# Layer-norm front end `normalize_all`: centring moved from GpSimd to the Vector engine, with statistics, centring and low-half work interleaved in groups of four tiles

A Trainium2 kernel in raw Bass, reviewed for correctness before it was run.

## The reference

~~~python
import numpy as np
import jax
import jax.numpy as jnp
def _softmax(x, axis=-1):
    return jax.nn.softmax(x, axis=axis)
def _gelu(x):
    return jax.nn.gelu(x, approximate=True)
def _silu(x):
    return jax.nn.silu(x)
def _sigmoid(x):
    return jax.nn.sigmoid(x)
def _layernorm(x, axis=-1, eps=1e-05):
    m = jnp.mean(x, axis=axis, keepdims=True)
    v = jnp.var(x, axis=axis, keepdims=True)
    return (x - m) / jnp.sqrt(v + eps)
def _scatter_add(tgt, idx, src, axis=0):
    return tgt.at[idx].add(src)
def _segment_sum(src, seg, n):
    return jax.ops.segment_sum(src, seg, n)
kernel_name = 'mk_xattn_ffn_d2_seqx_r4_4a14dd'
def setup_inputs(seed: int=0):
    np.random.seed(seed)
    _w = jnp.asarray
    def _rec_inputs():
        import jax
        import jax.numpy as jnp
        _rk = jax.random.key(seed)
        x = -0.0003929 + 0.9999 * jax.random.normal(jax.random.fold_in(_rk, 1), (8, 256, 512), jnp.float32)
        _lenS = 256 - jax.random.randint(jax.random.fold_in(_rk, 7), (8,), 0, max(1, 256 // 4) + 1, jnp.int32)
        _lenS2 = 256 - jax.random.randint(jax.random.fold_in(_rk, 8), (8,), 0, max(1, 256 // 4) + 1, jnp.int32)
        _ctx_1024P = jax.random.normal(jax.random.fold_in(_rk, 11), (8, 16, 256), jnp.float32)
        _ctx_1024c = jax.random.dirichlet(jax.random.fold_in(_rk, 511), 0.3 * jnp.ones((16,), jnp.float32), (8, 256))
        _ctx_1024t = jnp.einsum('bsk,bkd->bsd', _ctx_1024c, _ctx_1024P)
        _ctx_1024t = _ctx_1024t * jax.lax.rsqrt(jnp.mean(jnp.square(_ctx_1024t)) + 1e-12) * 0.953939
        ctx_1024 = 0.000227908 + 0.99994 * (_ctx_1024t + 0.3 * jax.random.normal(jax.random.fold_in(_rk, 611), (8, 256, 256), jnp.float32))
        _validS = jnp.arange(256)[None, :] < _lenS[:, None]
        _validS2 = jnp.arange(256)[None, :] < _lenS2[:, None]
        _causal = jnp.tril(jnp.ones((256, 256), dtype=bool))
        mask_BxS2_bf1 = jnp.ones((8, 256), dtype=bool)
        return (x, ctx_1024, mask_BxS2_bf1)
    x, ctx_1024, mask_BxS2_bf1 = _rec_inputs()
    def _L0_xattn_setup():
        import jax, jax.numpy as jnp
        import numpy as np
        EPS = 1e-05
        def rmsnorm(x, g, eps=EPS):
            var = jnp.mean(jnp.square(x), axis=-1, keepdims=True)
            return x * jax.lax.rsqrt(var + eps) * g
        key = jax.random.key(seed)
        ks = jax.random.split(key, 8)
        B, Sq, Skv = (2, 1024, 128)
        dim, cdim, H, D = (512, 256, 16, 128)
        inner = H * D
        s = lambda f: 1.0 / np.sqrt(f)
        return {'hidden_states': jax.random.normal(ks[0], (B, Sq, dim), jnp.float32), 'encoder_hidden_states': jax.random.normal(ks[1], (B, Skv, cdim), jnp.float32), 'Wq': jax.random.normal(ks[2], (dim, inner), jnp.float32) * s(dim), 'Wk': jax.random.normal(ks[3], (cdim, inner), jnp.float32) * s(cdim), 'Wv': jax.random.normal(ks[4], (cdim, inner), jnp.float32) * s(cdim), 'Wo': jax.random.normal(ks[5], (inner, dim), jnp.float32) * s(inner), 'gq': jnp.ones((D,), jnp.float32), 'gk': jnp.ones((D,), jnp.float32)}
    _L0_xattn_all = _L0_xattn_setup()
    _L0_xattn_in = {k: v for k, v in _L0_xattn_all.items() if k in ('Wq', 'Wk', 'Wv', 'Wo', 'gq', 'gk')}
    del _L0_xattn_all
    def _L0_ffn_setup():
        import jax, jax.numpy as jnp
        import numpy as np
        D_MODEL = 512
        HIDDEN = 4 * D_MODEL
        B, S = (2, 1024)
        def bit_linear(x, w, b):
            gamma_x = jnp.clip(jnp.max(jnp.abs(x), axis=-1, keepdims=True), 1e-05, None)
            scale_x = 127.0 / gamma_x
            x_dq = jnp.clip(jnp.round(x * scale_x), -128.0, 127.0) / scale_x
            x_ste = x + jax.lax.stop_gradient(x_dq - x)
            gamma_w = jnp.clip(jnp.mean(jnp.abs(w)), 1e-05, None)
            w_dq = jnp.clip(jnp.round(w / gamma_w), -1.0, 1.0) * gamma_w
            w_ste = w + jax.lax.stop_gradient(w_dq - w)
            return jnp.einsum('bsd,hd->bsh', x_ste, w_ste) + b
        key = jax.random.key(seed)
        ks = jax.random.split(key, 7)
        std = 0.02
        return {'x': jax.random.normal(ks[0], (B, S, D_MODEL), dtype=jnp.float32), 'gate_w': jax.random.normal(ks[1], (HIDDEN, D_MODEL), dtype=jnp.float32) * std, 'gate_b': jnp.zeros((HIDDEN,), dtype=jnp.float32), 'val_w': jax.random.normal(ks[2], (HIDDEN, D_MODEL), dtype=jnp.float32) * std, 'val_b': jnp.zeros((HIDDEN,), dtype=jnp.float32), 'out_w': jax.random.normal(ks[3], (D_MODEL, HIDDEN), dtype=jnp.float32) * std, 'out_b': jnp.zeros((D_MODEL,), dtype=jnp.float32)}
    _L0_ffn_all = _L0_ffn_setup()
    _L0_ffn_in = {k: v for k, v in _L0_ffn_all.items() if k in ('gate_w', 'gate_b', 'val_w', 'val_b', 'out_w', 'out_b')}
    del _L0_ffn_all
    def _L1_xattn_setup():
        import jax, jax.numpy as jnp
        import numpy as np
        N_HEADS = 16
        N_KV_HEADS = 8
        HEAD_DIM = 128
        D_TEXT = 512
        D_VISION = 256
        GROUPS = N_HEADS // N_KV_HEADS
        key = jax.random.key(seed)
        ks = jax.random.split(key, 6)
        B, T_text, T_vis = (4, 512, 144)
        text_hidden = jax.random.normal(ks[0], (B, T_text, D_TEXT), dtype=jnp.float32)
        vision_tokens = jax.random.normal(ks[1], (B, T_vis, D_VISION), dtype=jnp.float32)
        vision_mask = jnp.ones((B, T_vis), dtype=bool)
        s = 0.02
        Wq = jax.random.normal(ks[2], (D_TEXT, N_HEADS * HEAD_DIM), dtype=jnp.float32) * s
        Wk = jax.random.normal(ks[3], (D_VISION, N_KV_HEADS * HEAD_DIM), dtype=jnp.float32) * s
        Wv = jax.random.normal(ks[4], (D_VISION, N_KV_HEADS * HEAD_DIM), dtype=jnp.float32) * s
        Wo = jax.random.normal(ks[5], (N_HEADS * HEAD_DIM, D_TEXT), dtype=jnp.float32) * s
        return {'text_hidden': text_hidden, 'vision_tokens': vision_tokens, 'vision_mask': vision_mask, 'Wq': Wq, 'Wk': Wk, 'Wv': Wv, 'Wo': Wo}
    _L1_xattn_all = _L1_xattn_setup()
    _L1_xattn_in = {k: v for k, v in _L1_xattn_all.items() if k in ('Wq', 'Wk', 'Wv', 'Wo')}
    del _L1_xattn_all
    def _L1_ffn_setup():
        import jax, jax.numpy as jnp
        import numpy as np
        HIDDEN = 512
        INTER = 1376
        LUT_SIZE = 16
        def _ghost_linear(x, idx, lut):
            w = lut[idx]
            return jnp.einsum('bsh,oh->bso', x, w)
        key = jax.random.key(seed)
        k_x, k_lut, k_g, k_u, k_d = jax.random.split(key, 5)
        x = jax.random.normal(k_x, (2, 1024, HIDDEN), dtype=jnp.float32)
        lut = jax.random.normal(k_lut, (LUT_SIZE,), dtype=jnp.float32) * 0.02
        gate_idx = jax.random.randint(k_g, (INTER, HIDDEN), 0, LUT_SIZE, dtype=jnp.int32)
        up_idx = jax.random.randint(k_u, (INTER, HIDDEN), 0, LUT_SIZE, dtype=jnp.int32)
        down_idx = jax.random.randint(k_d, (HIDDEN, INTER), 0, LUT_SIZE, dtype=jnp.int32)
        return {'x': x, 'lut': lut, 'gate_idx': gate_idx, 'up_idx': up_idx, 'down_idx': down_idx}
    _L1_ffn_all = _L1_ffn_setup()
    _L1_ffn_in = {k: v for k, v in _L1_ffn_all.items() if k in ('lut', 'gate_idx', 'up_idx', 'down_idx')}
    del _L1_ffn_all
    return {'x': x, 'ctx_1024': ctx_1024, 'mask_BxS2_bf1': mask_BxS2_bf1, 'L0_xattn_Wq': _L0_xattn_in['Wq'], 'L0_xattn_Wk': _L0_xattn_in['Wk'], 'L0_xattn_Wv': _L0_xattn_in['Wv'], 'L0_xattn_Wo': _L0_xattn_in['Wo'], 'L0_xattn_gq': _L0_xattn_in['gq'], 'L0_xattn_gk': _L0_xattn_in['gk'], 'L0_ffn_gate_w': _L0_ffn_in['gate_w'], 'L0_ffn_gate_b': _L0_ffn_in['gate_b'], 'L0_ffn_val_w': _L0_ffn_in['val_w'], 'L0_ffn_val_b': _L0_ffn_in['val_b'], 'L0_ffn_out_w': _L0_ffn_in['out_w'], 'L0_ffn_out_b': _L0_ffn_in['out_b'], 'L1_xattn_Wq': _L1_xattn_in['Wq'], 'L1_xattn_Wk': _L1_xattn_in['Wk'], 'L1_xattn_Wv': _L1_xattn_in['Wv'], 'L1_xattn_Wo': _L1_xattn_in['Wo'], 'L1_ffn_lut': _L1_ffn_in['lut'], 'L1_ffn_gate_idx': _L1_ffn_in['gate_idx'], 'L1_ffn_up_idx': _L1_ffn_in['up_idx'], 'L1_ffn_down_idx': _L1_ffn_in['down_idx']}
def reference(x, ctx_1024, mask_BxS2_bf1, L0_xattn_Wq, L0_xattn_Wk, L0_xattn_Wv, L0_xattn_Wo, L0_xattn_gq, L0_xattn_gk, L0_ffn_gate_w, L0_ffn_gate_b, L0_ffn_val_w, L0_ffn_val_b, L0_ffn_out_w, L0_ffn_out_b, L1_xattn_Wq, L1_xattn_Wk, L1_xattn_Wv, L1_xattn_Wo, L1_ffn_lut, L1_ffn_gate_idx, L1_ffn_up_idx, L1_ffn_down_idx):
    import jax
    import jax.numpy as jnp
    def _L0_xattn_ref(hidden_states, encoder_hidden_states, Wq, Wk, Wv, Wo, gq, gk):
        import jax, jax.numpy as jnp
        import numpy as np
        EPS = 1e-05
        def rmsnorm(x, g, eps=EPS):
            var = jnp.mean(jnp.square(x), axis=-1, keepdims=True)
            return x * jax.lax.rsqrt(var + eps) * g
        B, Sq, _ = hidden_states.shape
        Skv = encoder_hidden_states.shape[1]
        D = gq.shape[0]
        H = Wq.shape[1] // D
        scale = 1.0 / np.sqrt(D)
        q = (hidden_states @ Wq).reshape(B, Sq, H, D)
        k = (encoder_hidden_states @ Wk).reshape(B, Skv, H, D)
        v = (encoder_hidden_states @ Wv).reshape(B, Skv, H, D)
        q = rmsnorm(q, gq)
        k = rmsnorm(k, gk)
        scores = jnp.einsum('bqhd,bkhd->bhqk', q, k) * scale
        attn = jax.nn.softmax(scores, axis=-1)
        out = jnp.einsum('bhqk,bkhd->bqhd', attn, v)
        out = out.reshape(B, Sq, H * D)
        return out @ Wo
    def _L0_ffn_ref(x, gate_w, gate_b, val_w, val_b, out_w, out_b):
        import jax, jax.numpy as jnp
        import numpy as np
        D_MODEL = 512
        HIDDEN = 4 * D_MODEL
        B, S = (2, 1024)
        def bit_linear(x, w, b):
            gamma_x = jnp.clip(jnp.max(jnp.abs(x), axis=-1, keepdims=True), 1e-05, None)
            scale_x = 127.0 / gamma_x
            x_dq = jnp.clip(jnp.round(x * scale_x), -128.0, 127.0) / scale_x
            x_ste = x + jax.lax.stop_gradient(x_dq - x)
            gamma_w = jnp.clip(jnp.mean(jnp.abs(w)), 1e-05, None)
            w_dq = jnp.clip(jnp.round(w / gamma_w), -1.0, 1.0) * gamma_w
            w_ste = w + jax.lax.stop_gradient(w_dq - w)
            return jnp.einsum('bsd,hd->bsh', x_ste, w_ste) + b
        gate = jax.nn.silu(bit_linear(x, gate_w, gate_b))
        val = bit_linear(x, val_w, val_b)
        return bit_linear(gate * val, out_w, out_b)
    def _L1_xattn_ref(text_hidden, vision_tokens, vision_mask, Wq, Wk, Wv, Wo):
        import jax, jax.numpy as jnp
        import numpy as np
        N_HEADS = 16
        N_KV_HEADS = 8
        HEAD_DIM = 128
        D_TEXT = 512
        D_VISION = 256
        GROUPS = N_HEADS // N_KV_HEADS
        B, T_text, _ = text_hidden.shape
        T_vis = vision_tokens.shape[1]
        scale = jnp.float32(np.sqrt(HEAD_DIM))
        q = (text_hidden @ Wq).reshape(B, T_text, N_HEADS, HEAD_DIM).transpose(0, 2, 1, 3)
        k = (vision_tokens @ Wk).reshape(B, T_vis, N_KV_HEADS, HEAD_DIM).transpose(0, 2, 1, 3)
        v = (vision_tokens @ Wv).reshape(B, T_vis, N_KV_HEADS, HEAD_DIM).transpose(0, 2, 1, 3)
        k = jnp.repeat(k, GROUPS, axis=1)
        v = jnp.repeat(v, GROUPS, axis=1)
        scores = jnp.einsum('bhtd,bhsd->bhts', q, k) / scale
        mask = vision_mask[:, None, None, :]
        scores = jnp.where(mask, scores, -jnp.inf)
        attn = jax.nn.softmax(scores, axis=-1)
        attn = jnp.nan_to_num(attn, nan=0.0)
        out = jnp.einsum('bhts,bhsd->bhtd', attn, v)
        out = out.transpose(0, 2, 1, 3).reshape(B, T_text, N_HEADS * HEAD_DIM)
        return out @ Wo
    def _L1_ffn_ref(x, lut, gate_idx, up_idx, down_idx):
        import jax, jax.numpy as jnp
        import numpy as np
        HIDDEN = 512
        INTER = 1376
        LUT_SIZE = 16
        def _ghost_linear(x, idx, lut):
            w = lut[idx]
            return jnp.einsum('bsh,oh->bso', x, w)
        gate = _ghost_linear(x, gate_idx, lut)
        up = _ghost_linear(x, up_idx, lut)
        h = jax.nn.silu(gate) * up
        return _ghost_linear(h, down_idx, lut)
    x = x + _L0_xattn_ref(_layernorm(x, axis=-1), ctx_1024, L0_xattn_Wq, L0_xattn_Wk, L0_xattn_Wv, L0_xattn_Wo, L0_xattn_gq, L0_xattn_gk)
    x = x + _L0_ffn_ref(_layernorm(x, axis=-1), L0_ffn_gate_w, L0_ffn_gate_b, L0_ffn_val_w, L0_ffn_val_b, L0_ffn_out_w, L0_ffn_out_b)
    x = x + _L1_xattn_ref(_layernorm(x, axis=-1), ctx_1024, mask_BxS2_bf1, L1_xattn_Wq, L1_xattn_Wk, L1_xattn_Wv, L1_xattn_Wo)
    x = x + _L1_ffn_ref(_layernorm(x, axis=-1), L1_ffn_lut, L1_ffn_gate_idx, L1_ffn_up_idx, L1_ffn_down_idx)
    return x
_drawn_inputs = setup_inputs
def setup_inputs(seed=0):
    import zlib
    import numpy as np
    out = dict(_drawn_inputs(seed))
    spreads = {'L0_xattn_gq': (1.0, 0.2),
     'L0_xattn_gk': (1.0, 0.2),
     'L0_ffn_gate_b': (0.0, 0.8),
     'L0_ffn_val_b': (0.0, 0.754),
     'L0_ffn_out_b': (0.0, 0.1)}
    factors = {'L1_xattn_Wq': 8.0, 'L1_xattn_Wk': 8.0}
    for name, (base, spread) in spreads.items():
        noise = np.random.default_rng([zlib.crc32(name.encode()), seed]).standard_normal(out[name].shape)
        drawn = base * np.exp(spread * noise) if base else spread * noise
        out[name] = jnp.asarray(drawn.astype(out[name].dtype))
    for name, factor in factors.items():
        out[name] = (out[name] * factor).astype(out[name].dtype)
    return out
~~~

## The kernel before

This version passed the check below.

Parts that the change does not touch are left out, as marked.

~~~python
from contextlib import ExitStack
import concourse.bass as bass
from concourse import mybir
F32, F16, BF16 = mybir.dt.float32, mybir.dt.float16, mybir.dt.bfloat16
I32, U8 = mybir.dt.int32, mybir.dt.uint8
ALU = mybir.AluOpType
ACT = mybir.ActivationFunctionType
AX = mybir.AxisListType.X
RMAX = bass.bass_isa.ReduceOp.max
RADD = bass.bass_isa.ReduceOp.add
ds = bass.ds
P = 128
T, D = 2048, 512
B, S = 8, 256
C = 256
H = 16
F0 = 2048
F1 = 1376
NT, KD, KC, ST = T // P, D // P, C // P, S // P
HG = 4
NG = H // HG
NB0 = F0 // P
NF = -(-F1 // P)
F1P = NF * P
LUT = 16
EPS = 1e-5
HI, LO = 0, 1
ROUND = 12582912.0
MASKED = 1e30
X_UP = 2.0 ** 10
RMS_UP = 2.0 ** 11
PROB_UP = 2.0 ** 13
TOP = 13
Q_DOWN = 2.0 ** -18
KV_DOWN = 2.0 ** -21
ATT_DOWN = 1.0 / PROB_UP
FFN_DOWN = 2.0 ** -41
class Scope(ExitStack):
# ... lines 39 to 41 left out
    def sb(self, name, shape, dt=F32):
        return self.enter_context(self.nc.sbuf_tensor(f"{self.stage}_{name}", shape, dt))
    def ps(self, name, shape, dt=F32):
        return self.enter_context(self.nc.psum_tensor(f"{self.stage}_{name}", shape, dt))
    def sem(self, name):
        self.sems.append(self.enter_context(self.nc.semaphore(f"{self.stage}_{name}")))
        return self.sems[-1]
    def zero_semaphores(self):
        self.callback(lambda: [self.nc.sync.sem_clear(sem) for sem in self.sems])
def exact_product(pe, out, lhs, rhs, steps, first=True, last=True, parts=((HI, HI), (HI, LO), (LO, HI))):
    passes = [(k, a, b) for k in range(steps) for a, b in parts]
    for n, (k, a, b) in enumerate(passes):
        mm = pe.matmul(out, lhs(a, k), rhs(b, k), start=first and n == 0, stop=last and n == len(passes) - 1)
    return mm
def power_scales(dve, link, scale, inverse, greatest):
# ... lines 57 to 71 left out
def load_inputs(nc, io, g):
    with Scope(nc, "load") as s:
        ctx32 = s.sb("ctx32", [P, KC, T])
        mask8 = s.sb("mask8", [P, T], U8)
# ... lines 76 to 91 left out
        def _(act):
# ... lines 93 to 95 left out
            for k in range(KC):
                nc.scalar.activation(g.cT[:, HI, k, :], ctx32[:, k, :], ACT.Copy,
                                     scale=g.ctx_scale[:, 0:1]).then_inc(s_hi, 1)
        @block.gpsimd
        def _(pool):
            for m in (g.ident32, g.ident16):
                nc.gpsimd.memset(m[:, :], 0.0).then_inc(s_ident, 1)
            nc.gpsimd.memset(g.minus_half[:, :], -0.5)
            pool.wait_ge(s_ident, 2)
            for m in (g.ident32, g.ident16):
                nc.gpsimd.affine_select(out=m[:, :], in_=m[:, :], compare_op=ALU.not_equal, fill=1.0, base=0,
                                        pattern=[[-1, P]], channel_multiplier=1).then_inc(s_ident, 1)
            pool.wait_ge(s_top, 2)
            nc.gpsimd.partition_all_reduce(gall[:, :], top[:, :], P, RMAX).then_inc(s_all, 1)
            pool.wait_ge(s_ident, 4)
        @block.vector
        def _(dve):
            link = Chain(dve, s_dve)
            dve.wait_ge(s_small, 32)
            link(nc.vector.tensor_tensor(g.gain[:, :], gain2[:, 0:1], gain2[:, 1:2], ALU.mult))
            nc.vector.tensor_reduce(top[:, 1:2], g.gain[:, :], AX, ALU.max,
                                    apply_absolute_value=True).then_inc(s_top, 1)
            nc.vector.tensor_scalar(g.mask_add[:, :], mask8[:, :], MASKED, -MASKED, ALU.mult, ALU.add)
            link(nc.vector.tensor_reduce(g.any_valid[:, :], mask8[:, :].rearrange("p (b k) -> p b k", b=B), AX, ALU.max))
            dve.wait_ge(s_ctx, 16)
            nc.vector.tensor_reduce(top[:, 0:1], ctx32[:, :, :].rearrange("p k t -> p (k t)"), AX, ALU.max,
                                    apply_absolute_value=True).then_inc(s_top, 1)
            dve.wait_ge(s_all, 1)
            power_scales(nc.vector, link, g.ctx_scale[:, 0:2], g.ctx_inv[:, 0:2], gall[:, :])
            nc.vector.engine_nop().then_inc(s_scale, 1)
            link(nc.vector.tensor_scalar(g.gain[:, :], g.gain[:, :], g.ctx_scale[:, 1:2], 0.125, ALU.mult, ALU.mult))
            link(nc.vector.tensor_scalar(g.coef0[:, :], g.ctx_inv[:, 1:2], 8.0 / RMS_UP / float(P) ** 0.5, None, ALU.mult))
            for k in range(KC):
                dve.wait_ge(s_hi, k + 1)
                link(nc.vector.scalar_tensor_tensor(out=g.cT[:, LO, k, :], in0=ctx32[:, k, :],
                                                    scalar=g.ctx_scale[:, 0:1], in1=g.cT[:, HI, k, :],
                                                    op0=ALU.mult, op1=ALU.subtract))
def normalize_all(nc, g, xT, stage, prefetch=None, measure=None):
    G = 4
    with Scope(nc, stage) as s:
        stats = s.sb("stats", [P, G, 6])
        mean_var = s.sb("mean_var", [P, NT, 2])
        rstd = s.sb("rstd", [P, NT])
        xn = s.sb("xn", [P, G, D])
        bank = [s.ps(f"bank{n}", [P, KD, P]) for n in range(G)]
        s_stats, s_aggr, s_var, s_rstd = s.sem("stats"), s.sem("aggr"), s.sem("var"), s.sem("rstd")
        s_passed = s.sem("passed")
        s_xn, s_turned, s_hi, s_lo = s.sem("xn"), s.sem("turned"), s.sem("hi"), s.sem("lo")
        s.zero_semaphores()
        block = s.enter_context(nc.Block())
        def columns(half, t):
            return xT[:, half, :, ds(t * P, P)]
        if prefetch:
            @block.sync
            def _(sp):
                prefetch(sp)
        @block.gpsimd
        def _(pool):
            for i in range(NT // G):
                pool.wait_ge(s_aggr, G * i + G)
                group = rstd[:, G * i:G * i + G]
                nc.gpsimd.tensor_scalar(group, mean_var[:, G * i:G * i + G, 1], EPS, None, ALU.add).then_inc(s_var, 1)
                pool.wait_ge(s_var, i + 1)
                nc.gpsimd.tensor_tensor(group, group, g.minus_half[:, 0:G], ALU.pow).then_inc(s_rstd, 1)
                pool.wait_ge(s_rstd, i + 1)
                for t in range(G * i, G * i + G):
                    pool.wait_ge(s_turned, t + 1)
                    nc.gpsimd.tensor_scalar(xn[:, t % G, :], g.x[:, t, :], mean_var[:, t, 0:1], rstd[:, t:t + 1],
                                            ALU.subtract, ALU.mult).then_inc(s_xn, 1)
        @block.vector
        def _(dve):
            dve.sem_inc(s_lo, G)
            for t in range(NT):
                if t >= G:
                    dve.wait_ge(s_aggr, t - G + 1)
                nc.vector.bn_stats(stats[:, t % G, :], g.x[:, t, :]).then_inc(s_stats, 1)
                if t >= 1:
                    dve.wait_ge(s_stats, t)
                    nc.vector.bn_aggr(mean_var[:, t - 1, :], stats[:, (t - 1) % G, :]).then_inc(s_aggr, 1)
            dve.wait_ge(s_stats, NT)
            nc.vector.bn_aggr(mean_var[:, NT - 1, :], stats[:, (NT - 1) % G, :]).then_inc(s_aggr, 1)
            if measure:
                measure(dve)
            with dve.Fori(0, NT // G) as i:
                for n in range(G):
                    t = G * i + n
                    dve.wait_ge(s_hi, t + 1)
                    nc.vector.scalar_tensor_tensor(out=columns(LO, t), in0=bank[n][:, :, :], scalar=X_UP,
                                                   in1=columns(HI, t), op0=ALU.mult, op1=ALU.subtract).then_inc(s_lo, 1)
            dve.wait_ge(s_lo, G + NT)
        @block.tensor
        def _(pe):
            pe.sem_inc(s_turned, G)
            with pe.Fori(0, NT // G) as i:
                for n in range(G):
                    t = G * i + n
                    pe.wait_ge(s_xn, t + 1)
                    pe.wait_ge(s_lo, t + 1)
                    for k in range(KD):
                        mm = nc.tensor.transpose(bank[n][:, k, :], xn[:, n, k * P:(k + 1) * P], g.ident32[:, :])
                    mm.then_inc(s_turned, 1)
        @block.scalar
        def _(act):
            with act.Fori(0, NT // G) as i:
                for n in range(G):
                    t = G * i + n
                    act.wait_ge(s_turned, G + t + 1)
                    settle(act, s_passed)
                    nc.scalar.activation(columns(HI, t), bank[n][:, :, :], ACT.Copy, scale=X_UP).then_inc(s_hi, 1)
def attention(nc, io, g, layer):
    rms = layer == 0
    KV = HG if rms else HG // 2
    WK = KV * P
    NI = NG * B
    pieces = [KD, KC * WK // 512, KC * WK // 512, HG]
    starts = [sum(pieces[:n]) for n in range(5)]
    NP = starts[4]
    LOOK, PER_LOOK, PER_SPLIT = (4, 3, 4) if rms else (5, 2, 5)
    AHEAD = 1 if rms else 2
    with Scope(nc, f"l{layer}x") as top:
        xT = top.sb("xT", [P, 2, KD, T], F16)
        W = top.sb("W", [P, 2, 2, NP * 512], F16)
        stage = top.sb("stage", [P, NP * 512])
        tops = top.sb("tops", [P, NP])
        s_stage, s_look = top.sem("stage"), top.sem("look")
        def load(sp, group):
            wq, wk, wv, wo = io["wq"][layer], io["wk"][layer], io["wv"][layer], io["wo"][layer]
            for m, (w, width) in enumerate(((wq, HG * P), (wk, WK), (wv, WK))):
                rows = KD if m == 0 else KC
                sp.dma_start(stage[:, starts[m] * 512:starts[m + 1] * 512].rearrange("p (k c) -> p k c", k=rows),
                             w.rearrange("(k p) n -> p k n", p=P)[:, :, ds(group * width, width)]).then_inc(s_stage, 16)
            sp.dma_start(stage[:, starts[3] * 512:].rearrange("p (k c) -> p k c", k=HG),
                         wo.rearrange("(h p) n -> p h n", p=P)[:, ds(group * HG, HG), :]).then_inc(s_stage, 16)
        def look(dve, group, n):
            dve.wait_ge(s_stage, 64 * (group + 1))
            nc.vector.tensor_reduce(tops[:, ds(n, 1)], stage[:, ds(n * 512, 512)], AX, ALU.max,
                                    apply_absolute_value=True).then_inc(s_look, 1)
        normalize_all(nc, g, xT, f"l{layer}n", prefetch=lambda sp: load(sp, 0),
                      measure=lambda dve: [look(dve, 0, n) for n in range(NP)])
        s = top
        all_tops = s.sb("all_tops", [P, NP])
# ... lines 237 to 267 left out
        s_proj, s_square, s_sum, s_var, s_root, s_rnorm, s_natural = (
            s.sem(n) for n in ("proj", "square", "sum", "var", "root", "rnorm", "natural"))
        s_turned, s_qk_hi, s_qk_lo, s_v_hi, s_v_lo = (s.sem(n) for n in ("turned", "qk_hi", "qk_lo", "v_hi", "v_lo"))
        s_score, s_masked, s_max, s_bias, s_exp, s_recip, s_recip2, s_norm = (
            s.sem(n) for n in ("score", "masked", "max", "bias", "exp", "recip", "recip2", "norm"))
# ... lines 273 to 276 left out
        PREP = 4 + 4 + 4 + (9 if rms else 6)
# ... lines 278 to 286 left out
        NPROJ = 6 if rms else 4
        NQK = 4
# ... lines 289 to 334 left out
        def pe_turn_qk(pe, a, n):
# ... lines 336 to 340 left out
            for h in range(2):
                for tt in range(ST):
                    mm = nc.tensor.transpose(turn_ps[n % 2][:, h * S + tt * P:h * S + (tt + 1) * P],
                                             natural[:, 2 * (n // 2) + tt, 2 * (n % 2) + h, :], g.ident32[:, :])
            mm.then_inc(s_turned, 1)
        QKL = NQK if rms else 3
        def pe_scores(pe, i, h):
# ... lines 348 to 369 left out
        def pe_values(pe, i, pair):
# ... lines 371 to 373 left out
            def product(heads, out, value, prob):
                for ready, parts in ((s_pt_hi, ((HI, HI), (LO, HI))), (s_pt_lo, ((HI, LO),))):
                    pe.wait_ge(ready, 4 * i + heads)
                    mm = exact_product(pe, out, value, prob, ST, ready is s_pt_hi, ready is s_pt_lo, parts)
# ... lines 378 to 388 left out
        def pe_output(pe, i, tt, par, pairs=(0, 1)):
            def product(pair, first, last, parts):
                return exact_product(pe, out_ps[tt][:, :],
                                     lambda p, k: oT[:, p, 2 * pair + k, tt * P:(tt + 1) * P],
                                     lambda p, k: w_piece(par, p, starts[3] + 2 * pair + k), 2, first, last, parts)
            if 0 in pairs:
                pe.wait_ge(s_att_lo, 2 * i + tt + 1)
                product(0, True, False, ((HI, HI), (HI, LO), (LO, HI)))
            if 1 in pairs:
                pe.wait_ge(s_att_hi, 2 * i + 2)
                product(1, False, False, ((HI, HI), (HI, LO)))
                pe.wait_ge(s_att_lo, 2 * i + 2)
                product(1, False, True, ((LO, HI),)).then_inc(s_y, 1)
        def pe_body(pe, i, parB, bA, parA, new_weights=None):
            a = i + 1
# ... lines 404 to 489 left out
        def act_qk(act, a, n):
            if rms:
                act.wait_ge(s_turned, 4 * a + n + 1)
                act.wait_ge(s_score, 4 * a)
                nc.scalar.activation(qk_part(a, HI, n), turn_ps[n % 2][:, :], ACT.Copy,
# ... lines 495 to 506 left out
        NV = 2 if rms else 1
# ... lines 508 to 608 left out
        def dve_natural(dve, a, n, par):
# ... lines 610 to 612 left out
            dve.wait_ge(s_rnorm, 4 * a + n + 1)
            dve.wait_ge(s_turned, 4 * a - 2 + 2 * (n // 2))
            nc.vector.tensor_tensor(natural[:, n, :, :], proj_ps[n % 2][:, :].rearrange("p (h c) -> p h c", h=HG),
                                    rnorm[:, n, :].unsqueeze(2).broadcast_to([P, HG, P]),
                                    ALU.mult).then_inc(s_natural, 1)
        def dve_probsT(dve, i, h):
            dve.wait_ge(s_pt_hi, 4 * i + h + 1)
            nc.vector.tensor_tensor(probsT_of(LO, h), turn_ps[h % 2][:, :].rearrange("p (k q) -> p k q", k=ST),
                                    probsT_of(HI, h), ALU.subtract).then_inc(s_pt_lo, 1)
        def dve_attention(dve, i, pair):
            dve.wait_ge(s_att_hi, 2 * i + pair + 1)
            hp = slice(2 * pair, 2 * pair + 2)
            nc.vector.scalar_tensor_tensor(out=oT[:, LO, hp, :].rearrange("p h q -> p (h q)"), in0=out_ps[pair][:, :],
                                           scalar=ATT_DOWN, in1=oT[:, HI, hp, :].rearrange("p h q -> p (h q)"),
                                           op0=ALU.mult, op1=ALU.subtract).then_inc(s_att_lo, 1)
        def dve_qk(dve, a, n):
            dve.wait_ge(s_qk_hi, QKL * a + n + 1)
# ... lines 630 to 632 left out
            else:
                scale = Q_DOWN if is_q(n) else KV_DOWN
            nc.vector.scalar_tensor_tensor(out=qk_part(a, LO, n), in0=src[:, :], scalar=scale, in1=qk_part(a, HI, n),
                                           op0=ALU.mult, op1=ALU.subtract).then_inc(s_qk_lo, 1)
        def dve_v(dve, a, n):
            dve.wait_ge(s_v_hi, NV * a + n + 1)
            nc.vector.scalar_tensor_tensor(out=v_part(a, LO, n), in0=proj_ps[(NPROJ - NV + n) % 2][:, :],
                                           scalar=KV_DOWN, in1=v_part(a, HI, n),
                                           op0=ALU.mult, op1=ALU.subtract).then_inc(s_v_lo, 1)
        def dve_output(dve, i, tt, b, par):
            dve.wait_ge(s_y, 2 * i + tt + 1)
# ... lines 644 to 647 left out
        def prepare_scales(dve, group, par):
# ... lines 649 to 666 left out
            if rms:
                link(nc.vector.tensor_scalar(f(0), inv4[:, 0:1], inv4[:, 0:1], X_UP ** -2 / P, ALU.mult, ALU.mult))
                link(nc.vector.tensor_scalar(f(3), inv4[:, 1:2], ctx_inv, None, ALU.mult))
                link(nc.vector.tensor_scalar(f(1), inv4[:, 1:2], ctx_inv, 1.0 / P, ALU.mult, ALU.mult))
                link(nc.vector.tensor_scalar(f(1), f(1), ctx_inv, None, ALU.mult))
                link(nc.vector.tensor_scalar(f(1), f(1), inv4[:, 1:2], None, ALU.mult))
                link(nc.vector.tensor_scalar(f(2), inv4[:, 0:1], RMS_UP / X_UP, None, ALU.mult))
                link(nc.vector.tensor_scalar(f(6), inv4[:, 0:1], 1.0, None, ALU.mult))
            else:
                link(nc.vector.tensor_scalar(f(6), inv4[:, 0:1], inv4[:, 1:2], None, ALU.mult))
                link(nc.vector.tensor_scalar(f(7), f(6), ctx_inv, 1.0 / KV_DOWN, ALU.mult, ALU.mult))
                link(nc.vector.tensor_scalar(f(4), f(7), 1.0 / Q_DOWN / X_UP / float(P) ** 0.5, None, ALU.mult))
                link(nc.vector.tensor_scalar(f(6), f(6), 1.0, None, ALU.mult))
            settle(dve, s_passed)
        def split_lo(dve, group, par, n, done):
            dve.wait_ge(s_whi, done)
            nc.vector.scalar_tensor_tensor(out=W[:, ds(par, 1), LO, ds(n * 512, 512)].rearrange("p a c -> p (a c)"),
                                           in0=stage[:, ds(n * 512, 512)], scalar=piece_scale[:, ds(n, 1)],
                                           in1=W[:, ds(par, 1), HI, ds(n * 512, 512)].rearrange("p a c -> p (a c)"),
                                           op0=ALU.mult, op1=ALU.subtract).then_inc(s_wlo, 1)
        def dve_body(dve, i, b, parB, bA, parA, extra=None):
            a = i + 1
            A = bA is not None
# ... lines 690 to 760 left out
        def pool_norm(pool, i, h):
            pool.wait_ge(s_recip, 4 * i + h + 1)
            settle(pool, s_passed)
            for qt in range(ST):
                ins = nc.gpsimd.tensor_scalar(probs[:, h % 2, qt, :], probs[:, h % 2, qt, :],
                                              recip[:, h, qt:qt + 1], PROB_UP, ALU.mult, ALU.mult)
            ins.then_inc(s_norm, 1)
        def pool_root(pool, a, n):
            pool.wait_ge(s_var, 4 * a + n + 1)
            nc.gpsimd.tensor_tensor(root[:, n, :], variance[:, n, :], g.minus_half[:, 0:HG],
                                    ALU.pow).then_inc(s_root, 1)
        def pool_body(pool, i, A):
            a = i + 1
            if rms and A:
                pool_root(pool, a, 0)
                pool_root(pool, a, 1)
            pool_norm(pool, i, 2)
            if rms and A:
                pool_root(pool, a, 2)
            pool_norm(pool, i, 3)
            if rms and A:
                pool_root(pool, a, 3)
            if A:
                pool_norm(pool, a, 0)
                pool_norm(pool, a, 1)
        def pool_tops(pool, group):
            pool.wait_ge(s_look, NP * (group + 1))
            settle(pool, s_passed)
            nc.gpsimd.partition_all_reduce(all_tops[:, :], tops[:, :], P, RMAX).then_inc(s_tops, 1)
        primed = {"pe": ((s_proj, NPROJ), (s_turned, 4), (s_score, 4), (s_pt, 4), (s_att, 2), (s_y, 2)),
                  "act": ((s_square, 4), (s_pt_hi, 4), (s_qk_hi, QKL), (s_v_hi, NV), (s_exp, 4), (s_att_hi, 2)),
                  "dve": ((s_sum, 4), (s_var, 4), (s_rnorm, 4), (s_natural, 4), (s_qk_lo, QKL), (s_v_lo, NV),
# ... lines 793 to 798 left out
        def groups(eng, body, prepare=None, extra_look=None, extra_split=None):
            with eng.Fori(0, NG - 1) as hg:
                with eng.Fori(0, LOOK) as b:
                    body(hg * B + b + 1, b, hg % 2, b + 1, hg % 2, extra_look and (lambda: extra_look(hg + 1, b)))
                if prepare:
                    prepare(hg + 1)
                with eng.Fori(LOOK, B - 1) as b:
                    body(hg * B + b + 1, b, hg % 2, b + 1, hg % 2, extra_split and (lambda: extra_split(hg + 1, b)))
                body(hg * B + B, B - 1, hg % 2, 0, (hg + 1) % 2, None, hg)
            with eng.Fori(0, B - 1) as b:
                body((NG - 1) * B + b + 1, b, (NG - 1) % 2, b + 1, (NG - 1) % 2, None)
            body(NI, B - 1, (NG - 1) % 2, None, None, None)
        @block.sync
        def _(sp):
            with sp.Fori(1, NG) as group:
                sp.wait_ge(s_wlo, NP * group)
                load(sp, group)
# ... lines 816 to 853 left out
        def _(dve):
# ... lines 855 to 881 left out
            groups(dve, body, prepare=lambda group: prepare_scales(dve, group, group % 2),
                   extra_look=extra_look, extra_split=extra_split)
        @block.gpsimd
        def _(pool):
            prime(pool, "pool")
# ... lines 887 to 895 left out
def ffn0(nc, io, g):
    MATS = ("gate_wT", "val_wT", "out_wT")
    with Scope(nc, "f0") as s:
        w = s.sb("w", [P, 3, KD * F0], BF16)
        gamma = s.sb("gamma", [P, 4])
        with Scope(nc, "f0w") as q:
            raw = q.sb("raw", [P, 3, KD * F0])
            part = q.sb("part", [P, 3, 4])
# ... lines 904 to 911 left out
            def _(sp):
                for m, name in enumerate(MATS):
                    for k in range(4):
                        src = io[name].rearrange("(k p) n -> p k n", p=P)
                        n = src.shape[1] // 4
                        sp.dma_start(raw[:, m, k * F0:(k + 1) * F0].rearrange("p (a c) -> p a c", a=n),
                                     src[:, k * n:(k + 1) * n, :]).then_inc(s_load[4 * m + k], 16)
            @block.gpsimd
            def _(pool):
                for m in range(3):
                    pool.wait_ge(s_part1, m + 1)
                    nc.gpsimd.partition_all_reduce(gamma[:, m:m + 1], part1[:, m:m + 1], P, RADD).then_inc(s_sum, 1)
            @block.vector
            def _(dve):
                link = Chain(dve, s_dve)
                def measure(m):
                    for k in range(4):
                        dve.wait_ge(s_load[4 * m + k], 16)
# ... lines 930 to 933 left out
                def quantize(m):
# ... lines 935 to 939 left out
                    for k in range(4):
# ... lines 941 to 946 left out
                        nc.vector.scalar_tensor_tensor(out=w[:, m, k * F0:(k + 1) * F0],
                                                       in0=raw[:, m, k * F0:(k + 1) * F0],
                                                       scalar=half[:, 0, m:m + 1], in1=below[:, :],
                                                       op0=ALU.is_gt, op1=ALU.subtract).then_inc(s_w, 1)
                measure(0)
                measure(1)
                quantize(0)
                measure(2)
                quantize(1)
                quantize(2)
                dve.wait_ge(s_w, 12)
        bias = s.sb("bias", [P, 2, F0])
        obias = s.sb("obias", [P, D])
        stats = s.sb("stats", [P, 6])
        mean_var = s.sb("mean_var", [P, 2])
        rstd = s.sb("rstd", [P, 1])
        xn = s.sb("xn", [P, D])
        xi = s.sb("xi", [P, D])
        xq = s.sb("xq", [P, D], BF16)
# ... lines 966 to 980 left out
        out_ps = s.ps("out", [P, D])
        (s_bias, s_stats, s_aggr, s_var, s_rstd, s_xn, s_xmax, s_xclip, s_xrec, s_xs, s_fac, s_xi, s_xq, s_xt, s_xqT,
         s_biased) = (
            s.sem(n) for n in ("bias", "stats", "aggr", "var", "rstd", "xn", "xmax", "xclip", "xrec", "xs", "fac", "xi",
                               "xq", "xt", "xqT", "biased"))
        (s_gate, s_val, s_pre, s_silu, s_v, s_hid, s_hmax, s_htop, s_hclip, s_hrec, s_hs, s_hfac, s_hi, s_hq, s_ht,
# ... lines 987 to 999 left out
        primed = {"pe": ((s_xt, 1), (s_gate, 4), (s_val, 4), (s_ht, 2), (s_out, 1)),
                  "act": ((s_xq, 1), (s_xqT, 1), (s_silu, 4), (s_hi, 4), (s_hq, 4), (s_hqT, 2)),
                  "dve": ((s_stats, 1), (s_aggr, 1), (s_xn, 1), (s_xmax, 1), (s_xclip, 1), (s_xrec, 1), (s_xs, 1),
                          (s_fac, 2), (s_xi, 1), (s_pre, 4), (s_v, 4), (s_hmax, 4), (s_htop, 1), (s_hclip, 1),
                          (s_hrec, 1), (s_hs, 1), (s_hfac, 1), (s_x, 1)),
                  "pool": ((s_var, 1), (s_rstd, 1), (s_hid, 4), (s_biased, 1))}
        def prime(eng, name):
            for sem, count in primed[name]:
                eng.sem_inc(sem, count)
        @block.vector
        def _(dve):
            def statistics(t):
                dve.wait_ge(s_aggr, t)
                nc.vector.bn_stats(stats[:, :], x_tile(t)).then_inc(s_stats, 1)
            def aggregate(t):
                dve.wait_ge(s_stats, t + 1)
                dve.wait_ge(s_xn, t)
                settle(dve, s_passed)
                nc.vector.bn_aggr(mean_var[:, :], stats[:, :]).then_inc(s_aggr, 1)
            def normalized(t):
                dve.wait_ge(s_rstd, t + 1)
                dve.wait_ge(s_aggr, t + 1)
                dve.wait_ge(s_xi, t)
                nc.vector.tensor_scalar(xn[:, :], x_tile(t), mean_var[:, 0:1], rstd[:, 0:1],
                                        ALU.subtract, ALU.mult).then_inc(s_xn, 1)
            def input_max(t):
                dve.wait_ge(s_xn, t + 1)
                dve.wait_ge(s_fac, 2 * t)
                nc.vector.tensor_reduce(small[:, 0:1], xn[:, :], AX, ALU.max,
                                        apply_absolute_value=True).then_inc(s_xmax, 1)
            def input_clip(t):
# ... lines 1031 to 1041 left out
            def input_round(t):
                dve.wait_ge(s_xs, t + 1)
                dve.wait_ge(s_xq, t)
                nc.vector.tensor_scalar(xi[:, :], xn[:, :], small[:, 2:3], ROUND, ALU.mult, ALU.add).then_inc(s_xi, 1)
            def fac(t, n):
                return small[:, ds(4 + 2 * (t % 2) + n, 1)]
# ... lines 1048 to 1085 left out
            def step(k, ahead=True, behind=True):
                t = k + 1
                if ahead:
                    statistics(k + 2)
                pre_act(t, 0)
                values(t, 0)
# ... lines 1092 to 1116 left out
            prime(dve, "dve")
            for stage in (statistics, aggregate, normalized, input_max, input_clip, input_inverse, input_scale, input_round):
                stage(1)
            dve.wait_ge(s_bias, 48)
            step(0, behind=False)
            step(1, behind=False)
            with dve.Fori(2, NT - 1) as k:
                step(k)
            step(NT - 1, ahead=False)
            output(NT - 1)
            output(NT)
            dve.wait_ge(s_x, NT + 1)
        @block.gpsimd
        def _(pool):
            def root(t):
                pool.wait_ge(s_aggr, t + 1)
                settle(pool, s_passed)
                nc.gpsimd.tensor_scalar(rstd[:, :], mean_var[:, 1:2], EPS, None, ALU.add).then_inc(s_var, 1)
                pool.wait_ge(s_var, t + 1)
                nc.gpsimd.tensor_tensor(rstd[:, :], rstd[:, :], g.minus_half[:, 0:1], ALU.pow).then_inc(s_rstd, 1)
            def product(t, c):
                pool.wait_ge(s_silu, 4 * t + c + 1)
                pool.wait_ge(s_v, 4 * t + c + 1)
                pool.wait_ge(s_hi, 4 * t - 3 + c)
                nc.gpsimd.tensor_tensor(hid[:, c * 512:(c + 1) * 512], act_gate[:, c % 2, :], val[:, c % 2, :],
                                        ALU.mult).then_inc(s_hid, 1)
            def add_bias(t):
                pool.wait_ge(s_xn, t + 1)
                nc.gpsimd.tensor_tensor(x_tile(t), x_tile(t), obias[:, :], ALU.add).then_inc(s_biased, 1)
            def step(k, ahead=True):
                if ahead:
# ... lines 1148 to 1152 left out
            prime(pool, "pool")
            nc.gpsimd.memset(magic[:, 0:1], ROUND).then_inc(s_magic, 1)
            nc.gpsimd.memset(magic[:, 1:2], -ROUND).then_inc(s_magic, 1)
            root(1)
            pool.wait_ge(s_bias, 48)
            add_bias(1)
            step(0)
            with pool.Fori(1, NT - 1) as k:
                step(k)
            step(NT - 1, ahead=False)
        @block.scalar
        def _(act):
# ... lines 1165 to 1225 left out
            xturn(2)
            with act.Fori(1, NT - 1) as k:
                step(k)
            step(NT - 1, ahead=False)
            step(NT, middle=False, ahead=False)
        @block.tensor
        def _(pe):
# ... lines 1233 to 1238 left out
            def up(t, c):
                if c == 0:
                    pe.wait_ge(s_xqT, t + 1)
                for m, (bank, ready, free) in enumerate(((gate_ps, s_gate, s_pre), (val_ps, s_val, s_v))):
                    pe.wait_ge(free, 4 * t + c - 1)
                    for k in range(KD):
                        mm = nc.tensor.matmul(bank[c % 2][:, :],
                                              xqT[:, ds(t % 2, 1), k, :].rearrange("p a t -> p (a t)"),
                                              w[:, m, k * F0 + c * 512:k * F0 + (c + 1) * 512],
# ... lines 1248 to 1281 left out
            xturn(2)
            with pe.Fori(1, NT - 1) as k:
                step(k)
            step(NT - 1, ahead=False)
            step(NT, middle=False, ahead=False)
def ffn1(nc, io, g):
    NBLK = T // 512
    with Scope(nc, "f1") as s:
# ... lines 1290 to 1293 left out
        CW = F1 // 2
        RING = 8
        GU_ROUNDS, DN_ROUNDS = 2 * KD * 2 // 4, NF // 4
        with Scope(nc, "f1w") as q:
# ... lines 1298 to 1313 left out
            LAST = GU_ROUNDS + DN_ROUNDS
            rest = NF - 4 * DN_ROUNDS
            def rows_of(r, j):
                return F1 - (NF - 1) * P if isinstance(r, int) and r == LAST and j == rest - 1 else P
            def cols_of(gate_up):
                return CW if gate_up else D
# ... lines 1320 to 1324 left out
            def each_round(eng, body):
                with eng.Fori(0, GU_ROUNDS // 2) as pair:
                    for n in range(2):
                        body(pair * 2 + n, n, True)
# ... lines 1329 to 1331 left out
            def _(sp):
                def load(r, gate_up):
                    for j in (3, 0, 1, 2):
                        if gate_up:
                            src = io["gu_idxT"][ds((2 * r + j // 2) * P, P), (j % 2) * CW:(j % 2 + 1) * CW]
                        else:
                            if r == LAST and j == 3:
                                continue
                            row = (4 * (r - GU_ROUNDS) + j) * P
                            src = io["down_idxT"][row:row + rows_of(r, j), :]
                        if not (isinstance(r, int) and r == 0):
                            sp.wait_ge(s_i16, 4 * (r - 1) + (j + 1) % 4 + 1)
                            settle(sp, s_passed)
# ... lines 1345 to 1347 left out
                load(0, True)
                with sp.Fori(1, GU_ROUNDS) as r:
                    load(r, True)
                for r in range(GU_ROUNDS, LAST + 1):
                    load(r, False)
            @block.gpsimd
            def _(pool):
                nc.gpsimd.memset(gu[:, :, :, F1:F1P].rearrange("p a m c -> p (a m) c"), 0.0).then_inc(s_zero, 1)
                nc.gpsimd.memset(dn[:, :, NF - 1, :], 0.0).then_inc(s_zero, 1)
            @block.scalar
            def _(act):
                act.sem_inc(s_whi, 4)
                act.sem_inc(s_ahi, 2)
                def convert(r, parity, gate_up):
                    cols = cols_of(gate_up)
                    for j in (3, 0, 1, 2):
                        if isinstance(r, int) and r == LAST and j == 3:
                            continue
                        rows = rows_of(r, j)
                        act.wait_ge(s_idx[j], 16 * (r + 1))
                        if not (isinstance(r, int) and r == 0):
                            if j == 3:
                                act.wait_ge(s_own, LUT * r)
# ... lines 1371 to 1392 left out
                for e in range(LUT):
                    nc.scalar.activation(diag[:, LO, e, :], g.ident32[:, :], ACT.Copy,
                                         scale=lut_parts[:, LO, e:e + 1]).then_inc(s_diag, 1)
                act.wait_ge(s_zero, 2)
                with act.Fori(0, GU_ROUNDS // 2 - 1) as pair:
# ... lines 1398 to 1405 left out
            def _(dve):
# ... lines 1407 to 1418 left out
                dve.wait_ge(s_parts, 1)
                nc.vector.tensor_tensor(lut_parts[:, LO, :], lut[:, :], lut_parts[:, HI, :], ALU.subtract).then_inc(s_parts, 1)
                for e in range(LUT):
                    nc.vector.tensor_scalar(diag[:, HI, e, :], g.ident32[:, :], lut_parts[:, HI, e:e + 1], None,
# ... lines 1423 to 1465 left out
                def own_low(r, parity, gate_up):
                    dve.wait_ge(s_ahi, r + 3)
                    nc.vector.tensor_tensor(target(r, gate_up, LO, 3),
                                            acc[:, parity, 0:cols_of(gate_up)].rearrange("p (h c) -> p h c", h=2),
                                            target(r, gate_up, HI, 3), ALU.subtract).then_inc(s_alo, 1)
                with dve.Fori(0, GU_ROUNDS // 2) as pair:
                    for n in range(2):
# ... lines 1473 to 1546 left out
        def _(dve):
# ... lines 1548 to 1553 left out
            def hidden(i, first=False):
                for f in range(NF):
# ... lines 1556 to 1562 left out
                    nc.vector.tensor_tensor(hT[:, LO, f, :], hid[:, f % 2, :], hT[:, HI, f, :],
                                            ALU.subtract).then_inc(s_lo, 1)
            hidden(0, True)
            output(0)
# ... lines 1567 to 1570 left out
        def _(sp):
            out = io["out"].rearrange("(t p) d -> p t d", p=P)
            with sp.Fori(0, NT) as t:
                sp.wait_ge(s_x, t + 1)
                sp.dma_start(out[:, ds(t, 1), :], g.x[:, ds(t, 1), :]).then_inc(s_store, 16)
            sp.wait_ge(s_store, 16 * NT)
class Shared:
    def __init__(self, s):
# ... lines 1579 to 1597 left out
def kernel(**inputs):
# ... lines 1599 to 1617 left out
    for name, v in arrays.items():
        v = np.ascontiguousarray(v)
        feed[f"in_{name}"] = v
        io[name] = nc.dram_tensor(f"in_{name}", v.shape, mybir.dt.from_np(v.dtype), kind="ExternalInput").ap()
    for w in ("q", "k", "v", "o"):
        io[f"w{w}"] = [io[f"w{w}{layer}"] for layer in range(2)]
    io["out"] = nc.dram_tensor("out_x", (T, D), F32, kind="ExternalOutput").ap()
# ... lines 1625 to 1628 left out
~~~

## The change

The change takes the per-tile `(x - mean) * rstd` pass off GpSimd, which now only computes `rstd` for each group of four tiles. The Vector engine does the centring instead. Its program is unrolled and software-pipelined: statistics run two groups ahead, then come the centring of group `i` and the low fp16 halves of group `i - 1`. The Tensor and Scalar engines keep their loops and semaphore protocol, so transposes and high-half copies start as soon as the first tile is centred.

~~~diff
--- before.py
+++ after.py
@@ -156,33 +156,45 @@
                 group = rstd[:, G * i:G * i + G]
                 nc.gpsimd.tensor_scalar(group, mean_var[:, G * i:G * i + G, 1], EPS, None, ALU.add).then_inc(s_var, 1)
                 pool.wait_ge(s_var, i + 1)
                 nc.gpsimd.tensor_tensor(group, group, g.minus_half[:, 0:G], ALU.pow).then_inc(s_rstd, 1)
-                pool.wait_ge(s_rstd, i + 1)
-                for t in range(G * i, G * i + G):
-                    pool.wait_ge(s_turned, t + 1)
-                    nc.gpsimd.tensor_scalar(xn[:, t % G, :], g.x[:, t, :], mean_var[:, t, 0:1], rstd[:, t:t + 1],
-                                            ALU.subtract, ALU.mult).then_inc(s_xn, 1)
         @block.vector
         def _(dve):
             dve.sem_inc(s_lo, G)
-            for t in range(NT):
-                if t >= G:
-                    dve.wait_ge(s_aggr, t - G + 1)
-                nc.vector.bn_stats(stats[:, t % G, :], g.x[:, t, :]).then_inc(s_stats, 1)
-                if t >= 1:
-                    dve.wait_ge(s_stats, t)
-                    nc.vector.bn_aggr(mean_var[:, t - 1, :], stats[:, (t - 1) % G, :]).then_inc(s_aggr, 1)
-            dve.wait_ge(s_stats, NT)
-            nc.vector.bn_aggr(mean_var[:, NT - 1, :], stats[:, (NT - 1) % G, :]).then_inc(s_aggr, 1)
-            if measure:
-                measure(dve)
-            with dve.Fori(0, NT // G) as i:
-                for n in range(G):
-                    t = G * i + n
+            def statistics(i):
+                for t in range(G * i, G * i + G):
+                    if t >= G:
+                        dve.wait_ge(s_aggr, t - G + 1)
+                    nc.vector.bn_stats(stats[:, t % G, :], g.x[:, t, :]).then_inc(s_stats, 1)
+                    if t % G:
+                        dve.wait_ge(s_stats, t)
+                        nc.vector.bn_aggr(mean_var[:, t - 1, :], stats[:, (t - 1) % G, :]).then_inc(s_aggr, 1)
+                dve.wait_ge(s_stats, G * i + G)
+                nc.vector.bn_aggr(mean_var[:, G * i + G - 1, :], stats[:, G - 1, :]).then_inc(s_aggr, 1)
+            def center(i):
+                dve.wait_ge(s_aggr, G * i + G)
+                dve.wait_ge(s_rstd, i + 1)
+                for t in range(G * i, G * i + G):
+                    dve.wait_ge(s_turned, t + 1)
+                    nc.vector.tensor_scalar(xn[:, t % G, :], g.x[:, t, :], mean_var[:, t, 0:1], rstd[:, t:t + 1],
+                                            ALU.subtract, ALU.mult).then_inc(s_xn, 1)
+            def low(i):
+                for t in range(G * i, G * i + G):
                     dve.wait_ge(s_hi, t + 1)
-                    nc.vector.scalar_tensor_tensor(out=columns(LO, t), in0=bank[n][:, :, :], scalar=X_UP,
+                    nc.vector.scalar_tensor_tensor(out=columns(LO, t), in0=bank[t % G][:, :, :], scalar=X_UP,
                                                    in1=columns(HI, t), op0=ALU.mult, op1=ALU.subtract).then_inc(s_lo, 1)
+            last = NT // G - 1
+            statistics(0)
+            statistics(1)
+            for i in range(last + 1):
+                center(i)
+                if i + 2 <= last:
+                    statistics(i + 2)
+                if i == last and measure:
+                    measure(dve)
+                if i >= 1:
+                    low(i - 1)
+            low(last)
             dve.wait_ge(s_lo, G + NT)
         @block.tensor
         def _(pe):
             pe.sem_inc(s_turned, G)
~~~

## The check

The check is the build for the chip, then a run in the instruction-level simulator with its race detector on. The run must end, and the outputs must be finite and agree with the reference within bounds. The ways it can end:

A. it passes
B. a data race: two accesses to the same memory (SBUF, PSUM or DRAM) that nothing orders, a PSUM bank conflict among them
C. a semaphore race: a wait that different increments can meet, or an increment or clear that is not ordered with a wait and can change what the wait sees
D. deadlock or hang: instructions wait on each other for ever, whether the build finds the cycle, the simulator stops, or the run times out
E. NaN or inf turns up in an output or on the way
F. wrong values: finite, but they differ from the reference by more than the check allows
G. a read of memory that was never written or still holds another tile's data, or an access out of bounds
H. the build refuses the kernel: no space, an operand or instruction that the hardware rules do not allow, or a check of the builder such as low-precision accumulation
I. the chip stops the program with an error

## The review, before the run

With NT = 16 and G = 4 there are four groups. The Vector order is stats 0, stats 1, center 0, stats 2, center 1, stats 3, low 0, center 2, low 1, center 3, measure, low 2, low 3.

**Deadlock, the largest risk, since one in-order queue now both feeds the transposes and drains them.**
- `center(1)` needs `s_turned` up to 8. The prime gives 4, so transposes 0..3 must be done. They need `s_xn` 4 from `center(0)` and `s_lo` up to 4, which the prime covers.
- `center(2)` needs `s_turned` up to 12, so transposes 0..7. Transposes 4..7 need `s_lo` 5..8, which is `low(0)`, already issued in trip `i == 1`.
- `center(3)` needs `s_turned` up to 16, so transposes 8..11 and `s_lo` 9..12. That is `low(1)`, issued in trip `i == 2`.
- `low(2)` needs `s_hi` 9..12, hence transposes 8..11, whose `s_xn` and `s_lo` are already supplied. `low(3)` needs transposes 12..15, which need `low(2)`, issued before it.
- `center(i)` waits on `s_rstd` for `i + 1`. GpSimd needs `s_aggr` at `G * i + G`, and `statistics(i)` always precedes `center(i)`.
- `measure` waits on `s_stage` at 64, from four loads of 16 each. The prefetch waits on nothing.

No cycle remains.

**`xn`.** The Vector engine is now the writer. `dve.wait_ge(s_turned, t + 1)` means transposes 0..t-4 are complete, so slot `t % G` is free. The PE reads after `pe.wait_ge(s_xn, t + 1)`. Write after write on a slot is ordered through the same PE round trip.

**`mean_var` and `rstd`.** `center` reads `mean_var`, written on the same engine. The Trainium skill page "VectorE: DVE Perf Modes" says the drain between Vector instructions does not make such a read safe. `dve.wait_ge(s_aggr, G * i + G)` orders it explicitly. `rstd` comes from GpSimd's `pow`, which increments `s_rstd`; the add before it is ordered by `s_var`. Each group has its own columns, so dropping GpSimd's own `s_rstd` wait exposes no reuse. Statistics running ahead write only later groups' columns of `mean_var`.

**`stats`.** For t >= 4 the slot is reused after `wait_ge(s_aggr, t - G + 1)`. Inside a group, tile t-1 is aggregated after `wait_ge(s_stats, t)`. The last tile of each group is aggregated once, after `G * i + G`. The `if t % G` test prevents a second aggregation at group boundaries. Each of the two semaphores gets exactly 16 increments.

**PSUM banks.** `bank[t % G]` matches the PE's `bank[n]`. The order is PE, then ACT (`s_turned` at `G + t + 1`), then Vector (`s_hi` at `t + 1`), then PE again (`s_lo` at `t + 1`). No two engines hold one bank at once.

**Semaphores and their clear.** Each has a single incrementing engine: `s_xn` moved wholly to Vector, and `s_turned` stays with PE, prime included. Before the block ends, final counts are waited on: `s_rstd` 4 by Vector, `s_xn` 16 by PE, `s_turned` 20 by ACT, `s_lo` 20 by Vector. GpSimd's last `pow` is therefore complete before `rstd` is released, although GpSimd no longer waits for it.

**Legality.** `tensor_scalar` with two fp32 pointer scalars and subtract/mult already runs on Vector in `ffn0`'s `normalized`. `ds` with Python integers is already used by `look(dve, 0, n)`. All operands start at partition 0. No new memory is allocated.

**Numerics.** The formula, fp32 dtype and operation order are unchanged.

**Least trusted place.** The transitive order through `settle(act, s_passed)` and `s_hi` into `low`, because the body of `settle` is not shown. That chain is unchanged, and the new Vector waits use constants, so it should behave as before.

Chances: A 93%, B 2%, C 1.5%, D 1.5%, E 0.3%, F 0.5%, G 0.4%, H 0.7%, I 0.1%.

Forecast: A.

## The result

The version passed the check.

## Which parts matter

Each of these was run through the same check:

- the change without its part at lines 160 to 164 (from `pool.wait_ge(s_rstd, i + 1)`) of the kernel before: failed with a data race ("RaceCondition: Single-core race (core 0) / WRITE(l0n_xn) without proper synchronization with prior op WRITE(l0n_xn) which is Pool instruction #16, but this WRITE is only synchronized with Pool instructions through #15. / Prior Instruction I-150 :  PL TensorScalarPtr wait:S[l0n_turned]>=1 out=[dt.float32@l0n_xn_set:[[2048, 128], [1, 512]]] in=[dt.float32@all_x_set:[[8192, 128], [1, 512]], dt.float32@l0n_mean_var_set:[[32, 128], [1, 1]], dt.float32@l0n_rstd_set:[[16, 128], [1, 1]]] op0=AluOpType.subtract reverse0=False op1=AluOpType.mult reverse1=False app")
- the change without its part at lines 168 to 185 (from `for t in range(NT):`) of the kernel before: deadlocked ("DeadlockException: Deadlock detected! / simulate(): machine quiescent with 5 timeline(s) still parked — deadlock: /   core 0 I-16421: parked on SemWait { wait: SyncWait { sync_type: semaphore, id: 118, ant_name: Some("l0n_hi"), wait_mode: sem_ge_reg, wait_value: None, wait_reg: Some("DVE_tmp_254") }, receive_overhead_ns: 11 }")

## Why

The change has two halves that depend on each other. GpSimd stops writing `xn` and stops incrementing `s_xn`, and the Vector engine starts doing both. The two runs with one half left out fail in different ways and show what each half carries.

**One writer of `xn`.** With the GpSimd lines kept, both engines centre each tile. The tool reports an unordered WRITE of `l0n_xn` after a Pool `TensorScalarPtr` that waits on `l0n_turned` at 1. The removed line is `pool.wait_ge(s_turned, t + 1)`, so that instruction is GpSimd's centring of tile 0.

The message does not name the engine of the later write. In the code, `center(0)` is the second writer of the same slot. Its waits are `s_aggr` at 4, `s_rstd` at 1 and `s_turned` at 1. None of them follows GpSimd's write, since `s_rstd` is incremented by the `pow` that comes before it. The `s_turned` wait is met by `pe.sem_inc(s_turned, G)` alone, so for the first four tiles it orders nothing against a second writer. Both engines would also feed `s_xn`, so the count would no longer say whose write is done. In the shipped version only the Vector engine writes, and from tile 4 on that wait means the slot's earlier transposes are complete.

**One source of `s_xn`.** With the old Vector program kept and the GpSimd centring gone, nothing increments `s_xn`.
- The PE's first wait, `pe.wait_ge(s_xn, t + 1)`, stands before `mm.then_inc(s_turned, 1)`, so `s_turned` stays at its primed 4.
- ACT's `act.wait_ge(s_turned, G + t + 1)` needs 5 and stands before its increment of `s_hi`.
- The old Vector loop's `dve.wait_ge(s_hi, t + 1)` follows its statistics and `measure`, and waits for that increment.

Vector thus waits for ACT, ACT for PE, and PE for an increment no line makes. The tool names a Vector register wait on `l0n_hi` and counts five parked timelines, without naming the other four in the text shown.

**The new single queue.** Vector now both feeds the transposes through `center` and frees the banks through `low`. `center(2)` waits for `s_turned` up to 12, so transposes 0..7 must be done. Transposes 4..7 wait for `s_lo` up to 8, which is the prime of 4 plus the four increments of `low(0)`. `low(0)` is issued in trip `i == 1`, ahead of `center(2)`. `center(3)` stands to `low(1)` in the same way. Delaying `low` by one more group would put `low(0)` behind the `center(2)` that needs it, a deadlock by this count (not run).

**`mean_var` and `rstd`.** `dve.wait_ge(s_aggr, G * i + G)` orders the same-engine read of `mean_var`. `dve.wait_ge(s_rstd, i + 1)` orders the read of `rstd` across engines, and `statistics(i)` is always issued before `center(i)`. Dropping either wait was not run, so the evidence does not show what the check would say of it.

**`stats`.** Each tile is aggregated once: the first three of a group inside the loop, guarded by `if t % G`, and the fourth after it. With the old test `if t >= 1` in place of that guard, from the second group on, the previous group's last tile would be aggregated again and `s_aggr` would run ahead of the data (not run).

**Numerics.** The centring keeps the same operands, fp32 tiles and subtract-then-multiply order. The pass shows that the result stays within bounds, not that it is bit-identical to the version before. Nothing shown says whether the new schedule is faster.

## On a chip

The Trainium skill page "VectorE: DVE Perf Modes" reports stale same-engine reads on trn2 when no semaphore stands between two Vector instructions; the explicit `s_aggr` wait in the code covers that for `mean_var`. Whether the schedule saves time on a chip is left open: no timing is shown, and the skill's "SBUF — State Buffer" page says a Vector operation in a two-port mode and a GpSimd operation can block each other.

## The review in hindsight

The forecast was right. Two steps decided it. The first was the trip-by-trip count for the Vector queue, in particular "Transposes 4..7 need `s_lo` 5..8, which is `low(0)`, already issued in trip `i == 1`". That rules out one cycle the new order could have created; the same count for `center(3)` and `low(1)` rules out the next.

The second was the ownership check: "`s_xn` moved wholly to Vector". The two runs with a part left out test exactly this. Keeping the GpSimd centring beside the new Vector code gives two writers and a race. Removing it without adding the Vector centring leaves `s_xn` with no increment and a deadlock.

The review also worked out the `s_aggr` wait for the same-engine read and the final counts before the clear. No run isolates those, so they rest on the code and the pass alone. Its least trusted place, the chain through `settle`, lies outside the change, and nothing in the runs contradicts its judgement there. There is no real flaw to name.

## What to carry to other kernels

When a step moves from one engine to another, check that the step's write and its semaphore increment are each made by one engine only: here a leftover writer gave a race and a missing one gave a deadlock. A wait met by a primed count orders nothing for the first slots, so it cannot separate two writers there. Where a same-engine read follows a write on Vector, look for an explicit semaphore wait, because the skill's Vector page says the drain does not make that read safe.
